# A change to a kernel

A Trainium2 kernel in raw Bass. Each change is traced through the code before it is run; then its result is given, and at the end why.

## The inputs

The reference program's inputs, by name, type and shape:

~~~text
x: float32 [8, 64, 512]
ctx_4096: float32 [8, 1601, 512]
mask_1x1xSxS2_ff0: float32 [1, 1, 64, 1601]
L0_xattn_q_proj_w: float32 [4096, 512]
L0_xattn_k_proj_w: float32 [1024, 512]
L0_xattn_v_proj_w: float32 [1024, 512]
L0_xattn_o_proj_w: float32 [512, 4096]
L0_xattn_q_norm_w: float32 [128]
L0_xattn_k_norm_w: float32 [128]
L0_attn_in_proj_w: float32 [10304, 512]
L0_attn_conv_weight: float32 [6144, 4]
L0_attn_conv_bias: float32 [6144]
L0_attn_dt_bias: float32 [64]
L0_attn_A_log: float32 [64]
L0_attn_D: float32 [64]
L0_attn_norm_weight: float32 [4096]
L0_attn_out_proj_w: float32 [512, 4096]
L0_ffn_route_w: float32 [8, 512]
L0_ffn_A: float32 [8, 16, 512]
L0_ffn_Bw: float32 [8, 512, 16]
~~~

## The kernel

This version passes the check below. Parts that the changes do not touch are left out, as marked.

~~~python
import concourse.bass as bass
from concourse import mybir
from contextlib import ExitStack
F32 = mybir.dt.float32
F16 = mybir.dt.float16
ALU = mybir.AluOpType
ACT = mybir.ActivationFunctionType
AX = mybir.AxisListType
P = 128
BATCH, TOK, HID = 8, 64, 512
KEYS = 1601
KC = HID // P
HEADS, KV_HEADS, HD = 32, 8, 128
REP = HEADS // KV_HEADS
QC = REP * TOK
KT = -(-KEYS // P)
TAIL = KEYS - (KT - 1) * P
KPAD = KT * P
CH = [(0, 400), (400, 400), (800, 400), (1200, KEYS - 1200)]
NCH = len(CH)
# ... lines 21 to 30 left out
def wait(eng, sem, value):
    if isinstance(value, int) and value <= 0:
        return
    eng.wait_ge(sem, value)
# ... lines 35 to 38 left out
def cross_attention(nc, ctxT, maskT, kv_parts, ctx_parts, q_hi, q_lo, q_stored, o_dram, out_proj, NB=BATCH):
    with ExitStack() as ctx:
        def sb(name, shape, dt):
            return ctx.enter_context(nc.sbuf_tensor(name, shape, dt))
        def pb(name, shape):
            return ctx.enter_context(nc.psum_tensor(name, shape, F32))
        def sem(name):
            return ctx.enter_context(nc.semaphore(name))
        U = KV_HEADS
        ctx_h, ctx_l = ctx_parts
        ctx_p = sb("ctx_p", [P, KC, PW], F32)
        w_h, w_l = kv_parts
        k_h = sb("k_h", [P, 2, KPAD], F16)
        k_l = sb("k_l", [P, 2, KPAD], F16)
        sq_f = sb("sq_f", [P, KPAD], F32)
        sq_h = sb("sq_h", [P, KPAD], F16)
        sq_l = sb("sq_l", [P, KPAD], F16)
        pick = sb("pick", [P, 4, KT * 4], F16)
        zr = sb("zr", [P, P], F32)
        v_h = sb("v_h", [P, 2, KT, 2 * HD], F16)
        v_l = sb("v_l", [P, 2, KT, 2 * HD], F16)
        S = sb("S", [P, 2, KT, QC], F32)
        p_h = sb("p_h", [P, 2, KT, QC], F16)
        p_l = sb("p_l", [P, 2, KT, QC], F16)
        mask = sb("mask", [P, KT, TOK], F32)
        qh = sb("qh", [P, 4, QC], F16)
        ql = sb("ql", [P, 4, QC], F16)
        o_st = sb("o_st", [P, 4, QC], F32)
# ... lines 67 to 70 left out
        psum_hl = sb("psum_hl", [P, 2, QC], F16)
        ones_h = sb("ones_h", [P, P], F16)
# ... lines 73 to 76 left out
        pF, pQ = out_proj.acc[0:3], out_proj.acc[3]
        pS = [pb(f"pS{i}", [P, 2, QC]) for i in range(2)]
        pO = [pb(f"pO{i}", [P, 2, QC]) for i in range(2)]
# ... lines 80 to 85 left out
        proj = sem("proj")
# ... lines 87 to 102 left out
        ph_ok = sem("ph_ok")
        pl_ok = sem("pl_ok")
        sum_ok = sem("sum_ok")
        pv_ok = sem("pv_ok")
        part_ok = sem("part_ok")
        den_ok = sem("den_ok")
        o_ok = sem("o_ok")
        o_stored = out_proj.o_stored
        HALF = [(0, 7), (7, KT)]
        VF = -(-KT // 2)
        LEAD = NCH + 3
        FILLS = U * NCH + U // 2 * VF
        def slot(s, i):
            return LEAD + (2 * NCH + VF) * (s // 2) + (NCH + VF - 3) * (s % 2) + i
        def keys_done(b, s):
            return FILLS * b + (slot(s - 1, NCH) if s else NCH)
        def values_done(b, s):
            return FILLS * b + slot(s - s % 2, NCH + VF - 3)
        CTX_USED = slot(U - 2, NCH + 4)
        def loop(eng, body):
            for b in range(NB):
                body(b, b % 2)
        def before(b, s, n):
# ... lines 126 to 128 left out
        def is_last(b):
            return isinstance(b, int) and b == NB - 1
# ... lines 131 to 133 left out
        def low(eng, b, s, h):
            u = U * b + s
            t0, t1 = HALF[h]
            wait(eng, ph_ok, 4 * u + 2 * h + 2)
            eng.tensor_tensor(p_l[:, s % 2, t0:t1, :], S[:, s % 2, t0:t1, :], p_h[:, s % 2, t0:t1, :],
                               ALU.subtract).then_inc(pl_ok, 1)
        def total(eng, b, s):
            u = U * b + s
            T = S[:, s % 2, :, :]
            wait(eng, pl_ok, 2 * (u + 1))
            eng.tensor_tensor(T[:, 0:6, :], T[:, 0:6, :], T[:, 6:12, :], ALU.add).then_inc(sum_ok, 1)
            wait(eng, sum_ok, 5 * u + 1)
            eng.tensor_tensor(T[:, 0:3, :], T[:, 0:3, :], T[:, 3:6, :], ALU.add).then_inc(sum_ok, 1)
            wait(eng, sum_ok, 5 * u + 2)
            eng.tensor_tensor(T[:, 0, :], T[:, 0, :], T[:, 1, :], ALU.add).then_inc(sum_ok, 1)
            eng.tensor_tensor(T[:, 2, :], T[:, 2, :], T[:, 12, :], ALU.add).then_inc(sum_ok, 1)
            wait(eng, sum_ok, 5 * u + 4)
            wait(eng, den_ok, u)
            eng.tensor_tensor(psum_hl[:, 0, :], T[:, 0, :], T[:, 2, :], ALU.add).then_inc(part_ok, 1)
            eng.tensor_tensor(psum_p[:, :], T[:, 0, :], T[:, 2, :], ALU.add).then_inc(sum_ok, 1)
            wait(eng, sum_ok, 5 * (u + 1))
            wait(eng, part_ok, 2 * u + 1)
            eng.tensor_tensor(psum_hl[:, 1, :], psum_p[:, :], psum_hl[:, 0, :], ALU.subtract).then_inc(part_ok, 1)
        @block.sync
        def _(sp):
            sp.wait_ge(consts, 5)
            sp.dma_start(mask[:, 0:KT - 1, :], maskT[0:(KT - 1) * P, :].rearrange("(t p) q -> p t q", p=P)).then_inc(mask_in, 16)
            sp.dma_start(mask[0:TAIL, KT - 1, :], maskT[(KT - 1) * P:KEYS, :]).then_inc(mask_in, 16)
# ... lines 162 to 165 left out
            def load_q(b, s):
                cols = slice(s * QC, (s + 1) * QC)
# ... lines 168 to 173 left out
            def store_pair(b, q):
                h = q % 2
                sp.wait_ge(o_ok, 2 * (U * b + 2 * q + 2))
                c = slice(2 * q * QC, (2 * q + 2) * QC)
                dst = o_dram[b] if isinstance(b, int) else o_dram.rearrange("b p n -> (b p) n")[bass.ds(b * P, P)]
                sp.dma_start(dst[:, c], o_st[:, 2 * h:2 * h + 2, :].rearrange("p u q -> p (u q)")).then_inc(o_stored[h], 16)
            def body(b, par):
                last = is_last(b)
                for s in range(U):
                    if s < NP and not last:
                        load_ctx(b + 1, s)
                    if last and s == 4:
                        sp.wait_ge(proj, FILLS * (b - 1) + CTX_USED)
                        sp.wait_ge(o_stored[0], 16 * (2 * b + 1))
                        out_proj.load(sp, 0)
                    if last and s == 6:
                        out_proj.load(sp, 1)
                    if last and s == 7:
# ... lines 192 to 197 stand in the diff
                        store_pair(b, s // 2 - 1)
                    if s < 4 or not last:
                        wait(sp, s_ok, 7 * (U * b + s + 1))
                        load_q(b + (s + 4) // U, (s + 4) % U)
            loop(sp, body)
            store_pair(NB - 1, U // 2 - 1)
        @block.tensor
        def _(pe):
            def split3(out, a, b, first, final):
                for j, (x, y) in enumerate(((a[0], b[0]), (a[0], b[1]), (a[1], b[0]))):
                    mm = pe.matmul(out, x, y, start=first and j == 0, stop=final and j == 2)
                return mm
            def key_fill(n, at, nb, par, head, i):
# ... lines 211 to 214 left out
                cols = slice(head * HD, (head + 1) * HD)
                for k in range(KC):
                    mm = split3(pF[at % 3][:, 0:w], (w_h[:, 0, k, cols], w_l[:, 0, k, cols]),
                                (ctx_h[par][:, k, c0:c0 + w], ctx_l[par][:, k, c0:c0 + w]), k == 0, k == KC - 1)
                mm.then_inc(proj, 1)
            def value_fill(n, at, par, job, f):
                wait(pe, fill_lo, n - 2)
                pair = job % (U // 2)
                cols = slice(pair * 2 * HD, (pair + 1) * 2 * HD)
                for t in range(2 * f, min(2 * f + 2, KT)):
                    m = min(P, KEYS - t * P)
                    for k in range(KC):
                        mm = split3(pF[at % 3][0:m, (t % 2) * 256:(t % 2) * 256 + 256],
                                    (ctx_h[par][:, k, t * P:t * P + m], ctx_l[par][:, k, t * P:t * P + m]),
                                    (w_h[:, 1, k, cols], w_l[:, 1, k, cols]), k == 0, k == KC - 1)
                mm.then_inc(proj, 1)
            def scores(b, s, p):
# ... lines 232 to 236 left out
                bank = pS[(s * 7 + p) % 2]
                for t in range(2 * p, min(2 * p + 2, KT)):
                    kk = slice(t * P, (t + 1) * P)
                    mm = split3(bank[:, t % 2, :], (k_h[:, s % 2, kk], k_l[:, s % 2, kk]),
                                (qh[:, s % 4, :], ql[:, s % 4, :]), True, True)
                mm.then_inc(s_ok, 1)
            def squares(b, s):
# ... lines 244 to 247 left out
                for n, part in enumerate((sq_h, sq_l)):
                    for t in range(KT):
                        c = t % 4
                        mm = pe.matmul(pQ[32 * c:32 * c + 32, 0:P], pick[:, t // 4, 0:32], part[:, t * P:(t + 1) * P],
                                       start=n == 0 and t < 4, stop=n == 1 and t >= KT - 4)
# ... lines 253 to 256 left out
            def turn_maxima(b, s):
                u = U * b + s
                wait(pe, mx_ok, u + 1)
                wait(pe, o_ok, 2 * (u - 1))
                for h in range(2):
                    mm = pe.transpose(pO[s % 2][:, 1, h * P:(h + 1) * P], mx[:, h * P:(h + 1) * P], ident[:, :])
                mm.then_inc(mt_ok, 1)
            def spread_maxima(b, s):
                wait(pe, top_ok, U * b + s + 1)
                for h in range(2):
                    mm = pe.transpose(pO[s % 2][:, 1, h * P:(h + 1) * P], top[:, h:h + 1].to_broadcast([P, P]), ident[:, :])
                mm.then_inc(mb_ok, 1)
            def values(b, s):
                u = U * b + s
                wait(pe, fill_lo, values_done(b, s))
                wait(pe, o_ok, 2 * (u - 1))
                bank = pO[s % 2]
                hv = slice((s % 2) * HD, (s % 2) * HD + HD)
                for t in range(KT):
                    for h in range(2):
                        if t == HALF[h][0]:
                            wait(pe, ph_ok, 4 * u + 2 * h + 2)
                            wait(pe, pl_ok, 2 * u + h + 1)
# ... lines 280 to 285 stand in the diff
                pe.matmul(pO[s % 2][:, 1, :], ones_h[:, :], psum_hl[:, 1, :], start=False, stop=True).then_inc(den_ok, 1)
            for i in range(NCH):
                key_fill(i, i, 0, 0, 0, i)
            for f in range(3):
                value_fill(NCH + f, NCH + f, 0, 0, f)
            pe.wait_ge(consts, 5)
            pe.wait_ge(idt, 2)
            squares(0, 0)
            turn_squares(0, 0)
            def body(b, par):
                for s in range(U):
                    ahead = not (is_last(b) and s == U - 1)
                    nb, head = b + (s + 1) // U, (s + 1) % U
                    earlier = before(b, s, 1)
                    def keys(i):
                        if ahead:
                            key_fill(FILLS * b + slot(s, i), slot(s, i), nb, (par + (s + 1) // U) % 2, head, i)
                    def vals(i):
                        if ahead and i < len(value_jobs(s)):
                            job, f = value_jobs(s)[i]
                            value_fill(FILLS * b + slot(s, NCH + i), slot(s, NCH + i), (par + job // (U // 2)) % 2, job, f)
                    def vals_earlier(i):
                        if earlier and i < len(value_jobs((s - 1) % U)):
                            eb, es = earlier
                            job, f = value_jobs(es)[i]
                            value_fill(FILLS * eb + slot(es, NCH + i), slot(es, NCH + i), (par - (1 if s == 0 else 0) + job // (U // 2)) % 2, job, f)
# ... lines 312 to 314 left out
                    if before(b, s, 2):
                        denominators(*before(b, s, 2))
# ... lines 317 to 321 left out
                    if not ahead:
                        pe.wait_ge(fill_lo, FILLS * NB)
                        out_proj.multiply(pe, 0, (0, 1))
# ... lines 325 to 327 left out
                    if not ahead:
                        pe.wait_ge(z_ok, U * NB)
                        out_proj.multiply(pe, 0, (2, 3))
# ... lines 331 to 333 left out
                    if earlier:
                        values(*earlier)
                    if not ahead:
                        out_proj.multiply(pe, 1, (0,))
                    turn_maxima(b, s)
                    if ahead:
                        squares(nb, head)
                    spread_maxima(b, s)
                    vals(1)
                    if ahead:
                        turn_squares(nb, head)
# ... lines 345 to 352 stand in the diff
                c0, w = PIECES[n]
                if n == 0:
                    wait(act, proj, FILLS * (b - 2) + CTX_USED)
                wait(act, ctx_in, 16 * (NP * (b - 1) + n + 1))
                act.activation(ctx_h[par][:, :, c0:c0 + w], ctx_p[:, :, 0:w], ACT.Copy, scale=S_CTX).then_inc(ctx_hi, 1)
            def key_fill(n, at, nb, head, i):
                u = U * nb + head
                c0, w = CH[i]
                bank = pF[at % 3]
                wait(act, proj, n + 1)
                if i == 0:
                    wait(act, s_ok, 7 * (u - 1))
                act.activation(k_h[:, head % 2, c0:c0 + w], bank[:, 0:w], ACT.Copy, scale=S_KV / (S_CTX * S_W))
                if i == 0:
                    wait(act, ss_ok, u)
                act.activation(sq_f[:, c0:c0 + w], bank[:, 0:w], ACT.Square, scale=S_SQ / (S_CTX * S_W))
                act.activation(sq_h[:, c0:c0 + w], bank[:, 0:w], ACT.Square, scale=S_SQ / (S_CTX * S_W)).then_inc(fill_hi, 1)
            def value_fill(n, at, b, job, f):
                wait(act, proj, n + 1)
                if f == 0:
                    wait(act, pv_ok, U * b + 2 * job - 2)
                tiles = min(2, KT - 2 * f)
                m = P if tiles == 2 else TAIL
                act.activation(v_h[0:m, job % 2, 2 * f:2 * f + tiles, :],
# ... lines 377 to 381 left out
            def exponentials(b, s, h):
                t0, t1 = HALF[h]
                wait(act, sub_ok, 2 * (U * b + s) + h + 1)
                act.activation(S[:, s % 2, t0:t1, :], S[:, s % 2, t0:t1, :], ACT.Exp, bias=lnb[:, 0:1]).then_inc(ph_ok, 1)
            def high(b, s, h):
                u = U * b + s
                t0, t1 = HALF[h]
                wait(act, pv_ok, u - 1)
                wait(act, ph_ok, 4 * u + 2 * h + 1)
                act.activation(p_h[:, s % 2, t0:t1, :], S[:, s % 2, t0:t1, :], ACT.Copy).then_inc(ph_ok, 1)
# ... lines 392 to 397 left out
            def body(b, par):
                last = is_last(b)
                for s in range(U):
                    ahead = not (last and s == U - 1)
                    nb, head = b + (s + 1) // U, (s + 1) % U
                    earlier = before(b, s, 1)
                    def keys(i):
                        if ahead:
                            key_fill(FILLS * b + slot(s, i), slot(s, i), nb, head, i)
                    def vals(i):
                        if ahead and i < len(value_jobs(s)):
                            job, f = value_jobs(s)[i]
                            value_fill(FILLS * b + slot(s, NCH + i), slot(s, NCH + i), b, job, f)
                    def vals_earlier(i):
                        if earlier and i < len(value_jobs((s - 1) % U)):
                            eb, es = earlier
                            job, f = value_jobs(es)[i]
                            value_fill(FILLS * eb + slot(es, NCH + i), slot(es, NCH + i), eb, job, f)
                    vals_earlier(2)
                    vals_earlier(3)
                    if earlier:
                        high(*earlier, 0)
# ... lines 420 to 423 left out
                    if earlier:
                        high(*earlier, 1)
                    if s < NP and not last:
                        ctx_split(b + 1, 1 - par, s)
                    if last and s in (5, 6):
                        out_proj.high(act, s - 5)
                    keys(2)
                    keys(3)
                    vals(0)
                    if ahead:
                        gather_squares(nb, head)
                    vals(1)
                    exponentials(b, s, 0)
            loop(act, body)
# ... lines 438 to 443 stand in the diff
            dve.memset(k_l[:, :, KEYS:KPAD], 0.0)
            dve.memset(sq_h[:, KEYS:KPAD], 0.0)
            dve.memset(sq_l[:, KEYS:KPAD], 0.0)
            dve.memset(pick[:, :, :], 0.0).then_inc(consts, 1)
            dve.wait_ge(consts, 1)
            for j in range(4):
# ... lines 450 to 452 left out
            dve.memset(ones_h[:, :], 1.0).then_inc(consts, 1)
            dve.memset(mask[:, KT - 1, :], NEG).then_inc(consts, 1)
            dve.memset(v_h[:, :, KT - 1, :], 0.0).then_inc(consts, 1)
            dve.memset(v_l[:, :, KT - 1, :], 0.0).then_inc(consts, 1)
# ... lines 457 to 466 left out
            def value_fill(n, at, job, f):
                dve.wait_ge(fill_hi, n + 1)
                tiles = min(2, KT - 2 * f)
                m = P if tiles == 2 else TAIL
                dve.scalar_tensor_tensor(out=v_l[0:m, job % 2, 2 * f:2 * f + tiles, :],
                                         in0=pF[at % 3][0:m, 0:256 * tiles].rearrange("p (t c) -> p t c", c=256),
                                         scalar=S_KV / (S_CTX * S_W), in1=v_h[0:m, job % 2, 2 * f:2 * f + tiles, :],
                                         op0=ALU.mult, op1=ALU.subtract).then_inc(fill_lo, 1)
            def norms(b, s):
                wait(dve, zt_ok, U * b + s + 1)
                dve.tensor_scalar(z[:, s % 2, :].rearrange("p (j c) -> p c j", c=4), pQ[:, P:2 * P].rearrange("p (c x) -> p c x", c=4)[:, :, 0:4], (S_KV * S_Q) ** 2 * HD * EPS, None, ALU.add).then_inc(z_ok, 1)
            def evacuate(b, s, p):
                u = U * b + s
                if p == 0:
                    wait(dve, rk_ok, u + 1)
                    wait(dve, sum_ok, 5 * (u - 1))
                wait(dve, s_ok, 7 * u + p + 1)
                bank = pS[(s * 7 + p) % 2]
                for t in range(2 * p, min(2 * p + 2, KT)):
                    ins = dve.scalar_tensor_tensor(
                        out=S[:, s % 2, t, :].rearrange("p (r q) -> p r q", r=REP),
                        in0=bank[:, t % 2, :].rearrange("p (r q) -> p r q", r=REP),
# ... lines 489 to 495 left out
            def overall(b, s):
                wait(dve, mt_ok, U * b + s + 1)
                dve.tensor_reduce(top[:, :], pO[s % 2][:, 1, :].rearrange("p (h c) -> p h c", h=2), AX.X, ALU.max).then_inc(top_ok, 1)
            def subtract(b, s, h):
                u = U * b + s
                if h == 0:
                    wait(dve, mb_ok, u + 1)
# ... lines 503 to 515 stand in the diff
            for i in range(NCH):
                key_fill(i, i, 0, i)
            for f in range(3):
                value_fill(NCH + f, NCH + f, 0, f)
            dve.wait_ge(mask_in, 32)
            def body(b, par):
                last = is_last(b)
                for s in range(U):
                    ahead = not (last and s == U - 1)
                    earlier = before(b, s, 1)
                    def keys(i):
                        if ahead:
                            key_fill(FILLS * b + slot(s, i), slot(s, i), (s + 1) % U, i)
                    def vals_earlier(i):
                        if earlier and i < len(value_jobs((s - 1) % U)):
                            eb, es = earlier
                            job, f = value_jobs(es)[i]
                            value_fill(FILLS * eb + slot(es, NCH + i), slot(es, NCH + i), job, f)
# ... lines 534 to 544 left out
                    if before(b, s, 2):
                        output(*before(b, s, 2))
# ... lines 547 to 553 left out
                    keys(3)
                    overall(b, s)
                    if s < NP and not last:
                        ctx_split(b + 1, 1 - par, s)
                    if last and s in (5, 6):
                        out_proj.low(dve, s - 5)
                    subtract(b, s, 0)
# ... lines 561 to 571 stand in the diff
                u = U * b + s
                c0, w = CH[i]
                wait(pool, fill_hi, n + 1)
                if i == 0:
                    wait(pool, ss_ok, u)
                pool.tensor_tensor(sq_l[:, c0:c0 + w], sq_f[:, c0:c0 + w], sq_h[:, c0:c0 + w], ALU.subtract).then_inc(sql_ok, 1)
            def power(b, s):
# ... lines 579 to 581 left out
                pool.tensor_tensor(rk[:, s % 2, 0:KT], z[:, s % 2, 0:KT], half[:, 0:KT], ALU.pow).then_inc(rk_ok, 1)
# ... lines 583 to 586 left out
            def body(b, par):
                last = is_last(b)
                for s in range(U):
                    ahead = not (last and s == U - 1)
                    nb, head = b + (s + 1) // U, (s + 1) % U
                    earlier = before(b, s, 1)
                    def squares(i):
                        if ahead:
                            low_squares(FILLS * b + slot(s, i), nb, head, i)
                    power(b, s)
                    if earlier:
                        low(pool, *earlier, 0)
                    squares(0)
                    squares(1)
                    if earlier:
                        low(pool, *earlier, 1)
                    squares(2)
                    squares(3)
                    if earlier:
                        total(pool, *earlier)
# ... lines 607 to 611 left out
TT = BATCH * TOK // P
ND = BATCH * TOK
# ... lines 614 to 623 left out
def split3(pe, out, a, b, first, final):
    for j, (x, y) in enumerate(((a[0], b[0]), (a[0], b[1]), (a[1], b[0]))):
        mm = pe.matmul(out, x, y, start=first and j == 0, stop=final and j == 2)
    return mm
class LayerNorm:
    def __init__(self, nc, ctx, tag, x, ident, eps, banks, out):
        self.nc, self.x, self.ident, self.eps, self.banks, self.out = nc, x, ident, eps, banks, out
        self.st = ctx.enter_context(nc.sbuf_tensor(f"{tag}_st", [P, TT, 6], F32))
        self.mv = ctx.enter_context(nc.sbuf_tensor(f"{tag}_mv", [P, TT, 2], F32))
        self.sd = ctx.enter_context(nc.sbuf_tensor(f"{tag}_sd", [P, TT], F32))
        self.rs = ctx.enter_context(nc.sbuf_tensor(f"{tag}_rs", [P, TT], F32))
        self.xn = ctx.enter_context(nc.sbuf_tensor(f"{tag}_xn", [P, TT, HID], F32))
        self.moments, self.std, self.rstd, self.normed, self.turned, self.done = [
            ctx.enter_context(nc.semaphore(f"{tag}_{name}"))
            for name in "moments std rstd normed turned done".split()]
        if len(out) == 2:
            self.high = ctx.enter_context(nc.semaphore(f"{tag}_high"))
    def vector(self, dve, x_in=None):
# ... lines 642 to 649 left out
        dve.reciprocal(self.rs[:, :], self.sd[:, :]).then_inc(self.rstd, 1)
# ... lines 651 to 661 left out
    def tile_normed(self, dve, t):
        dve.wait_ge(self.std, t + 1)
        dve.reciprocal(self.rs[:, t:t + 1], self.sd[:, t:t + 1]).then_inc(self.rstd, 1)
# ... lines 665 to 672 left out
    def tile_high(self, act, t):
        act.wait_ge(self.turned, t + 1)
        act.activation(self.out[0][:, :, t * P:(t + 1) * P], self.banks[t][:, :].rearrange("p (k c) -> p k c", k=KC),
                       ACT.Copy, scale=S_H).then_inc(self.high, 1)
    def tile_low(self, dve, t):
        th, tl = self.out
        cols = slice(t * P, (t + 1) * P)
        dve.wait_ge(self.high, t + 1)
        dve.scalar_tensor_tensor(out=tl[:, :, cols], in0=self.banks[t][:, :].rearrange("p (k c) -> p k c", k=KC), scalar=S_H,
                                 in1=th[:, :, cols], op0=ALU.mult, op1=ALU.subtract).then_inc(self.done, 1)
    def vector_turned(self, dve):
        for t in range(TT):
            bank = self.banks[t % len(self.banks)]
            cols = slice(t * P, (t + 1) * P)
            if len(self.out) == 1:
                dve.wait_ge(self.turned, t + 1)
                dve.tensor_copy(self.out[0][:, :, cols], bank[:, :].rearrange("p (k c) -> p k c", k=KC)).then_inc(self.done, 1)
            else:
                th, tl = self.out
                dve.wait_ge(self.high, t + 1)
                dve.scalar_tensor_tensor(out=tl[:, :, cols], in0=bank[:, :].rearrange("p (k c) -> p k c", k=KC), scalar=S_H,
# ... lines 694 to 697 left out
    def scalar_turned(self, act):
        if len(self.out) == 2:
            for t in range(TT):
                act.wait_ge(self.turned, t + 1)
                act.activation(self.out[0][:, :, t * P:(t + 1) * P], self.banks[t % len(self.banks)][:, :].rearrange("p (k c) -> p k c", k=KC),
                               ACT.Copy, scale=S_H).then_inc(self.high, 1)
# ... lines 704 to 715 left out
def queries(nc, x, wqT, norm_w, q_hi, q_lo, kvT, ctxT, kv_parts, ctx_parts, stored):
    with ExitStack() as ctx:
        def sb(name, shape, dt):
            return ctx.enter_context(nc.sbuf_tensor(name, shape, dt))
        def sem(name):
            return ctx.enter_context(nc.semaphore(name))
        GR = HEADS // 4
        xs = sb("q_x", [P, TT, HID], F32)
# ... lines 724 to 729 left out
        th = sb("q_th", [P, KC, ND], F16)
        tl = sb("q_tl", [P, KC, ND], F16)
        wst = sb("q_wst", [P, 2, KC, 512], F32)
        wh = sb("q_wh", [P, 2, KC, 512], F16)
        wl = sb("q_wl", [P, 2, KC, 512], F16)
# ... lines 735 to 740 left out
        kv_h, kv_l = kv_parts
# ... lines 742 to 745 left out
        ctx_h, ctx_l = [part[0] for part in ctx_parts]
        qh = sb("q_qh", [P, 2, BATCH, 4 * TOK], F16)
        ql = sb("q_ql", [P, 2, BATCH, 4 * TOK], F16)
# ... lines 749 to 795 left out
        def _(sp):
# ... lines 797 to 819 left out
            for g in range(3, GR):
# ... lines 821 to 824 left out
            store(sp, GR // 2 - 1, 1, stored[2])
        @block.gpsimd
        def _(pool):
            identity(pool, ident[:, :], idt)
            def body(pair, j):
                if not (isinstance(pair, int) and pair == GR // 2 - 1 and j == 1):
# ... lines 831 to 833 left out
        def _(pe):
# ... lines 835 to 844 left out
            def body(pair, j):
                g = 2 * pair + j
                wait(pe, w_lo, g + 1)
                for t in range(TT):
# ... lines 849 to 852 left out
                    for k in range(KC):
                        mm = split3(pe, pQ[t][:, :], (th[:, k, t * P:(t + 1) * P], tl[:, k, t * P:(t + 1) * P]),
                                    (wh[:, j, k, :], wl[:, j, k, :]), k == 0, k == KC - 1)
# ... lines 856 to 859 left out
            for t in range(TT - LAG, TT):
                turn(GR // 2 - 1, 1, t)
        @block.scalar
        def _(act):
            def high(pair, j, t):
                n = TT * (2 * pair + j) + t
                if t == 0:
                    wait(act, stored[j], 32 * pair)
                wait(act, t_ok, n + 1)
                if isinstance(pair, int) and pair == 0 and j == 0 and t == 0:
                    act.wait_ge(consts, 3)
                act.activation(qh[:, j, 2 * t:2 * t + 2, :].rearrange("p b c -> p (b c)"), pR[t % 2][:, :], ACT.Copy,
                               scale=nwp[:, 0:1]).then_inc(hi_ok, 1)
            def split(pair, j):
# ... lines 874 to 876 left out
                act.activation(wh[:, j, :, :], wst[:, j, :, :], ACT.Copy, scale=S_W).then_inc(w_hi, 1)
# ... lines 878 to 891 left out
            def body(pair, j):
                g = 2 * pair + j
                for t in range(TT):
                    if t == 2 and not (isinstance(g, int) and g == GR - 1):
# ... lines 896 to 899 left out
                    for h in range(4):
                        i = act.activation(sq[:, t % 2, h * HD:(h + 1) * HD], pQ[t][:, h * HD:(h + 1) * HD], ACT.Square,
# ... lines 902 to 904 left out
                    act.activation(sd[:, t % 2, :], ss[:, t % 2, :], ACT.Sqrt, bias=eps2[:, 0:1],
                                   scale=(S_H * S_W / S_Q) ** 2 / HD).then_inc(sd_ok, 1)
                    if earlier(pair, j, t):
                        high(*earlier(pair, j, t))
# ... lines 909 to 911 left out
            for t in range(TT - LAG, TT):
                high(GR // 2 - 1, 1, t)
        @block.vector
        def _(dve):
# ... lines 916 to 920 left out
            def split(pair, j):
                wait(dve, w_hi, 2 * pair + j + 1)
                dve.scalar_tensor_tensor(out=wl[:, j, :, :], in0=wst[:, j, :, :], scalar=S_W, in1=wh[:, j, :, :],
                                         op0=ALU.mult, op1=ALU.subtract).then_inc(w_lo, 1)
            def gap_split(kind, n):
                if kind == "W":
                    cols = slice(512 * (n % 2), 512 * (n % 2) + 512)
# ... lines 928 to 937 left out
            def low(pair, j, t):
                n = TT * (2 * pair + j) + t
                wait(dve, hi_ok, n + 1)
                dve.wait_ge(consts, 3)
                dve.scalar_tensor_tensor(out=ql[:, j, 2 * t:2 * t + 2, :].rearrange("p b c -> p (b c)"), in0=pR[t % 2][:, :], scalar=nwp[:, 0:1],
                                         in1=qh[:, j, 2 * t:2 * t + 2, :].rearrange("p b c -> p (b c)"),
                                         op0=ALU.mult, op1=ALU.subtract).then_inc(lo_ok, 1)
            def body(pair, j):
                g = 2 * pair + j
                for t in range(TT):
                    n = TT * g + t
                    if t == 2 and not (isinstance(g, int) and g == GR - 1):
                        split(pair + j, 1 - j)
                    wait(dve, sd_ok, n + 1)
                    dve.reciprocal(rs[:, t % 2, :], sd[:, t % 2, :]).then_inc(rs_ok, 1)
                    wait(dve, rs_ok, n + 1)
                    wait(dve, t_ok, n - TT + 1)
                    dve.tensor_tensor(qs[:, t, :].rearrange("p (h c) -> p h c", h=4),
                                      pQ[t][:, :].rearrange("p (h c) -> p h c", h=4),
                                      rs[:, t % 2, :].unsqueeze(2).to_broadcast([P, 4, HD]), ALU.mult).then_inc(qs_ok, 1)
                    if earlier(pair, j, t):
                        low(*earlier(pair, j, t))
# ... lines 960 to 962 left out
            for t in range(TT - LAG, TT):
                low(GR // 2 - 1, 1, t)
class OutputProjection:
    HS = 2
    GR = HEADS // HS
    GW = HS * TOK
    SLOTS = 4
    def __init__(self, nc, ctx, woT, o_dram, ctx_parts, kv_parts):
        self.woT, self.o_dram = woT, o_dram
        self.acc = [ctx.enter_context(nc.psum_tensor(f"p_acc{t}", [P, 512], F32)) for t in range(TT)]
        self.o_stored = [ctx.enter_context(nc.semaphore(f"o_stored{h}")) for h in range(2)]
        self.g_in = [ctx.enter_context(nc.semaphore(f"p_g_in{i}")) for i in range(self.SLOTS)]
        self.hi, self.lo, self.made = [ctx.enter_context(nc.semaphore("p_" + n)) for n in ("hi", "lo", "made")]
        HS, GW = self.HS, self.GW
        stage, parts = BATCH * GW * 2, HS * ND
        free_h, free_l = [part[0][:, :, :].rearrange("p k c -> p (k c)") for part in ctx_parts]
        keys_h, keys_l = [part[:, 0, :, :].rearrange("p k c -> p (k c)") for part in kv_parts]
        def staged(a):
            o, w = a[:, 0:stage].bitcast(F32), a[:, stage:2 * stage].bitcast(F32)
            return o.rearrange("p (b c) -> p b c", b=BATCH), w.rearrange("p (h c) -> p h c", h=HS)
        def operands(a):
# ... lines 984 to 1003 stand in the diff
        sp.dma_start(wst, self.woT[g * self.HS * P:(g + 1) * self.HS * P, :].rearrange("(h p) c -> p h c", p=P)).then_inc(self.g_in[i], 16)
    def high(self, act, g):
        i, turn = self.slot(g)
        ost, wst = self.st[i]
        oh, ol, wh, wl = self.parts[g % self.SLOTS]
        act.wait_ge(self.g_in[i], 32 * (turn + 1))
        wait(act, self.made, g + 1 - self.SLOTS)
        act.activation(oh.rearrange("p h (b q) -> p h b q", b=BATCH), ost.rearrange("p b (h q) -> p h b q", h=self.HS),
                       ACT.Copy, scale=S_O).then_inc(self.hi, 1)
        act.activation(wh, wst, ACT.Copy, scale=S_W).then_inc(self.hi, 1)
    def low(self, dve, g):
        ost, wst = self.st[self.slot(g)[0]]
        oh, ol, wh, wl = self.parts[g % self.SLOTS]
        dve.wait_ge(self.hi, 2 * g + 1)
        for h in range(self.HS):
            i = dve.scalar_tensor_tensor(out=ol[:, h, :].rearrange("p (b q) -> p b q", b=BATCH),
                                         in0=ost.rearrange("p b (h q) -> p h b q", h=self.HS)[:, h, :, :], scalar=S_O,
                                         in1=oh[:, h, :].rearrange("p (b q) -> p b q", b=BATCH), op0=ALU.mult, op1=ALU.subtract)
        i.then_inc(self.lo, 1)
        dve.wait_ge(self.hi, 2 * g + 2)
        dve.scalar_tensor_tensor(out=wl, in0=wst, scalar=S_W, in1=wh, op0=ALU.mult, op1=ALU.subtract).then_inc(self.lo, 1)
    def multiply(self, pe, g, tiles):
        oh, ol, wh, wl = self.parts[g % self.SLOTS]
        pe.wait_ge(self.lo, 2 * (g + 1))
        for t in tiles:
            cols = slice(t * P, (t + 1) * P)
            for h in range(self.HS):
                mm = split3(pe, self.acc[t][:, :], (oh[:, h, cols], ol[:, h, cols]), (wh[:, h, :], wl[:, h, :]),
                            g == 0 and h == 0, g == self.GR - 1 and h == self.HS - 1)
        if g == self.GR - 1 or g < self.GR - 2 and tiles[-1] == TT - 1:
            mm.then_inc(self.made, 1)
def output_projection(nc, start, proj, x, x1):
    with ExitStack() as ctx:
        proj.more(nc, ctx)
        xs = ctx.enter_context(nc.sbuf_tensor("p_x", [P, TT, HID], F32))
        x_in = ctx.enter_context(nc.semaphore("p_x_in"))
        added = ctx.enter_context(nc.semaphore("p_added"))
        GR = proj.GR
        banks = [ctx.enter_context(nc.psum_tensor(f"p_ln{t}", [P, 512], F32)) for t in range(TT)]
        root = ctx.enter_context(nc.sbuf_tensor("p_root", [P, 1], F32))
        ln = LayerNorm(nc, ctx, "pln", x1, start.ident[:, :], start.eps[:, 0:1], banks, (start.th, start.tl))
# ... lines 1045 to 1051 stand in the diff
                proj.load(sp, g)
            start.sync(sp)
# ... lines 1054 to 1060 stand in the diff
            act.activation(root[:, :], start.eps[:, 0:1], ACT.Sqrt)
            for t in range(TT):
                ln.tile_deviation(act, t)
# ... lines 1064 to 1070 stand in the diff
            def add(t):
                dve.wait_ge(proj.made, GR - 2 + t + 1)
                dve.scalar_tensor_tensor(out=x1[:, t, :], in0=proj.acc[t][:, :], scalar=1.0 / (S_O * S_W), in1=xs[:, t, :],
                                         op0=ALU.mult, op1=ALU.add).then_inc(added, 1)
                dve.wait_ge(added, t + 1)
                ln.tile_moments(dve, t)
            for t in range(TT):
                add(t)
                if t:
                    ln.tile_low(dve, t - 1)
                ln.tile_normed(dve, t)
            ln.tile_low(dve, TT - 1)
        @block.gpsimd
        def _(pool):
# ... lines 1085 to 1091 stand in the diff
                for g in (GR - 2, GR - 1):
                    proj.multiply(pe, g, (t,))
                if t:
                    ln.tile_turned(pe, t - 1)
            ln.tile_turned(pe, TT - 1)
class SsmStart:
    def __init__(self, nc, ctx, winG, wdtT, heads_par):
        def sb(name, shape, dt=F32):
            return ctx.enter_context(nc.sbuf_tensor("s_" + name, shape, dt))
# ... lines 1101 to 1103 left out
        self.after = sb("after", [P, P])
        self.eps = sb("eps", [P, 1])
        self.hp = sb("hp", [P, 2, SSM_HEADS])
        self.th, self.tl = [sb(n, [P, KC, ND], F16) for n in ("th", "tl")]
        self.wst, self.wh, self.wl = [sb(n, [P, KC, NIN * P], dt) for n, dt in (("wst", F32), ("wh", F16), ("wl", F16))]
        self.wdt, self.wdh, self.wdl = [sb(n, [P, KC, SSM_HEADS], dt) for n, dt in (("wdt", F32), ("wdh", F16), ("wdl", F16))]
# ... lines 1110 to 1112 left out
    def load(self, sp, w):
        sp.dma_start(self.wst[:, :, CW:], w[:, CW:].rearrange("(k p) c -> p k c", p=P)).then_inc(self.wB_in, 16)
        sp.dma_start(self.wst[:, :, 0:CW], w[:, 0:CW].rearrange("(k p) c -> p k c", p=P)).then_inc(self.wA_in, 16)
    def sync(self, sp):
        sp.dma_start(self.wdt[:, :, :], self.wdtT.rearrange("(k p) c -> p k c", p=P)).then_inc(self.wdt_in, 16)
        sp.dma_start(self.hp[:, :, :], self.heads_par).then_inc(self.hp_in, 16)
        self.load(sp, self.winG[0])
    def gpsimd(self, pool):
        ident, upto, after, idt = self.ident, self.upto, self.after, self.idt
# ... lines 1122 to 1135 left out
    def scalar(self, act):
        act.wait_ge(self.wdt_in, 16)
        act.activation(self.wdh[:, :, :], self.wdt[:, :, :], ACT.Copy, scale=S_W).then_inc(self.wdt_hi, 1)
        for c, w_in, w_hi in ((slice(CW, NIN * P), self.wB_in, self.wB_hi), (slice(0, CW), self.wA_in, self.wA_hi)):
            act.wait_ge(w_in, 16)
            act.activation(self.wh[:, :, c], self.wst[:, :, c], ACT.Copy, scale=S_W).then_inc(w_hi, 1)
    def vector(self, dve):
# ... lines 1143 to 1147 left out
        for c, w_hi, w_lo in ((slice(CW, NIN * P), self.wB_hi, self.wB_lo), (slice(0, CW), self.wA_hi, self.wA_lo)):
            dve.wait_ge(w_hi, 1)
            dve.scalar_tensor_tensor(out=self.wl[:, :, c], in0=self.wst[:, :, c], scalar=S_W, in1=self.wh[:, :, c],
                                     op0=ALU.mult, op1=ALU.subtract).then_inc(w_lo, 1)
def state_space_and_experts(nc, start, winG, woutG, params, x1, raT, bwT, out):
    with ExitStack() as ctx:
        def sb(name, shape, dt=F32):
            return ctx.enter_context(nc.sbuf_tensor(name, shape, dt))
        def sem(name):
            return ctx.enter_context(nc.semaphore("m_" + name))
        G = GROUPS
        ident, ones, upto, after, eps, hp = start.ident, start.ones, start.upto, start.after, start.eps, start.hp
        wst, wh, wl, wdh, wdl = start.wst, start.wh, start.wl, start.wdh, start.wdl
# ... lines 1161 to 1163 left out
        wost = sb("m_wost", [P, GCH, HID])
        woh = sb("m_woh", [P, 2, GCH, HID], F16)
        wol = sb("m_wol", [P, 2, GCH, HID], F16)
# ... lines 1167 to 1173 left out
        cv = sb("m_cv", [P, 2, ND])
        xq = sb("m_xq", [P, 2, BATCH, 2, TOK])
        bc = sb("m_bc", [P, 2, ND])
        gate = sb("m_gate", [P, 2, GCH, ND])
# ... lines 1178 to 1187 left out
        yh = sb("m_yh", [P, TT, GCH, P], F16)
        yl = sb("m_yl", [P, TT, GCH, P], F16)
# ... lines 1190 to 1194 left out
        fxn = sb("f_xn", [P, TT, HID])
        hT = sb("f_hT", [P, KC, ND])
        ra = sb("f_ra", [P, KC, NL])
        bw = sb("f_bw", [P, HID])
# ... lines 1199 to 1205 left out
        bank = [ctx.enter_context(nc.psum_tensor(f"m_b{i}", [P, 512], F32)) for i in range(4)]
        pI, pO = bank[0:3], bank[3]
# ... lines 1208 to 1220 left out
        out_bank = (pO, pI[1], pI[2], pI[0])
# ... lines 1222 to 1235 left out
        def _(sp):
            sp.dma_start(prm[:, :, :], params.rearrange("g p n -> p g n")).then_inc(par_in, 16)
            def load_A(g):
                wait(sp, wA_lo, g)
                w = winG[g] if isinstance(g, int) else winG.rearrange("g k c -> (g k) c")[bass.ds(g * HID, HID)]
# ... lines 1241 to 1262 left out
        def _(pool):
# ... lines 1264 to 1280 left out
            def low(g, t):
                wait(pool, yhi, TT * g + t + 1)
                pool.tensor_tensor(yl[:, t, :, :], y[:, t % 2, :, :], yh[:, t, :, :], ALU.subtract).then_inc(ylo, 1)
# ... lines 1284 to 1551 left out
        def _(act):
# ... lines 1553 to 1565 left out
            def split_A(g):
# ... lines 1567 to 1570 left out
                act.activation(wh[:, :, 0:CW], wst[:, :, 0:CW], ACT.Copy, scale=S_W).then_inc(wA_hi, 1)
            def split_B(g):
# ... lines 1573 to 1576 left out
                act.activation(wh[:, :, CW:], wst[:, :, CW:], ACT.Copy, scale=S_W).then_inc(wB_hi, 1)
# ... lines 1578 to 1595 left out
            def finish_conv(g, j):
# ... lines 1597 to 1599 left out
                if j < GCH:
                    act.activation(xq[:, j % 2, :, j // 2, :], cv[:, j % 2, :].rearrange("p (b q) -> p b q", b=BATCH), ACT.Silu).then_inc(silu, 1)
# ... lines 1602 to 1613 left out
            def high(g, t):
                wait(act, yg, TT * g + t + 1)
                wait(act, op, TT * (g - 1) + t + 1)
                act.activation(yh[:, t, :, :], y[:, t % 2, :, :], ACT.Copy).then_inc(yhi, 1)
# ... lines 1618 to 1731 left out
        def _(dve):
# ... lines 1733 to 1858 left out
            def normed(t):
                dve.wait_ge(x_std, t + 2)
                dve.reciprocal(frs[:, t:t + 1], fsd[:, t:t + 1]).then_inc(x_rstd, 1)
# ... lines 1862 to 1996 left out
def perceiver_block(nc, x, ctxT, maskT, wqT, wkT, wvT, woT, norm_w, winG, wdtT, woutG, params, heads_par, raT, bwT, out):
    q_hi = nc.dram_tensor("q_hi_scratch", [BATCH, P, HEADS * TOK], F16, kind="Internal").ap()
    q_lo = nc.dram_tensor("q_lo_scratch", [BATCH, P, HEADS * TOK], F16, kind="Internal").ap()
    o_dram = nc.dram_tensor("o_scratch", [BATCH, P, HEADS * TOK], F32, kind="Internal").ap()
    with ExitStack() as late:
        with ExitStack() as early:
            ctx_parts = [[early.enter_context(nc.sbuf_tensor(f"{n}{i}", [P, KC, KEYS + 3], F16, side="right")) for i in range(2)]
                         for n in ("ctx_h", "ctx_l")]
            kv_parts = [early.enter_context(nc.sbuf_tensor(n, [P, 2, KC, KV_HEADS * HD], F16, side="right")) for n in ("w_h", "w_l")]
            q_stored = [early.enter_context(nc.semaphore(f"q_stored{i}")) for i in range(3)]
            queries(nc, x, wqT, norm_w, q_hi, q_lo, (wkT, wvT), ctxT, kv_parts, ctx_parts, q_stored)
            proj = OutputProjection(nc, early, woT, o_dram, ctx_parts, kv_parts)
# ... lines 2009 to 2063 left out
~~~

## The check

Each version is built for the chip and then run in the instruction-level simulator with its race detector on. The run must end, and the outputs must be finite and agree with the reference within bounds. A version can fail by a data race, a semaphore race, a deadlock, NaN or inf, wrong values, a read of memory that it has not written, or a refusal by the build. The simulator fills memory that was never written with NaN and refuses most reads of bytes that still belong to an earlier tile. The race detector takes semaphore waits and drains, with what follows from them, as order. Queue order serves between TensorE's matmuls and transposes, except in the row-tile case below; on another engine it does not order a compute instruction's write after an earlier compute instruction's read, whatever the distance. It also counts as data races, when nothing orders them, two engines on one PSUM bank and 32-partition quadrant, reads included; two matmuls from different row tiles of one tiling mode into one bank and quadrant; and two Pool instructions in which different Q7 cores both read or both write the same 16 partitions, the cores being counted from each operand's start partition. A wait on an engine's compute instruction covers its earlier compute instructions. Most reads of SBUF or PSUM bytes last written under another tensor's name are refused, padding included.

## Change 1, to the kernel above

~~~diff
--- before.py
+++ after.py
@@ -192,6 +192,8 @@
                         sp.wait_ge(proj, keys_done(b, s))
                         out_proj.load(sp, 2)
                         out_proj.load(sp, 3)
+                        sp.wait_ge(o_stored[1], 16 * (2 * b + 1))
+                        out_proj.load(sp, 4)
                     if s == 1 and not (isinstance(b, int) and b == 0):
                         store_pair(b - 1, U // 2 - 1)
                     if s % 2 and s > 1:
@@ -280,6 +282,21 @@
                     mm = split3(bank[:, 0, :], (v_h[:, (s // 2) % 2, t, hv], v_l[:, (s // 2) % 2, t, hv]),
                                 (p_h[:, s % 2, t, :], p_l[:, s % 2, t, :]), t == 0, t == KT - 1)
                 mm.then_inc(pv_ok, 1)
+            def values_and_sums(b, s):
+                u = U * b + s
+                wait(pe, o_ok, 2 * u)
+                hv = slice((s % 2) * HD, (s % 2) * HD + HD)
+                for t0, t1 in HALF:
+                    h = HALF.index((t0, t1))
+                    wait(pe, ph_ok, 4 * u + 2 * h + 2)
+                    wait(pe, pl_ok, 2 * u + h + 1)
+                    for t in range(t0, t1):
+                        pv = split3(pO[s % 2][:, 0, :], (v_h[:, (s // 2) % 2, t, hv], v_l[:, (s // 2) % 2, t, hv]),
+                                    (p_h[:, s % 2, t, :], p_l[:, s % 2, t, :]), t == 0, t == KT - 1)
+                        pe.matmul(pO[1 - s % 2][:, 1, :], ones_h[:, :], p_h[:, s % 2, t, :], start=t == 0, stop=False)
+                        mm = pe.matmul(pO[1 - s % 2][:, 1, :], ones_h[:, :], p_l[:, s % 2, t, :], start=False, stop=t == KT - 1)
+                pv.then_inc(pv_ok, 1)
+                mm.then_inc(den_ok, 1)
             def denominators(b, s):
                 wait(pe, part_ok, 2 * (U * b + s + 1))
                 pe.matmul(pO[s % 2][:, 1, :], ones_h[:, :], psum_hl[:, 0, :], start=True, stop=False)
@@ -345,8 +362,8 @@
             loop(pe, body)
             denominators(NB - 1, U - 2)
             out_proj.multiply(pe, 1, (1, 2, 3))
-            values(NB - 1, U - 1)
-            denominators(NB - 1, U - 1)
+            values_and_sums(NB - 1, U - 1)
+            out_proj.multiply(pe, 2, range(TT))
         @block.scalar
         def _(act):
             def ctx_split(b, par, n):
@@ -438,6 +455,9 @@
             high(NB - 1, U - 1, 0)
             exponentials(NB - 1, U - 1, 1)
             high(NB - 1, U - 1, 1)
+            act.wait_ge(proj, FILLS * NB)
+            for g in (2, 3):
+                out_proj.high(act, g)
         @block.vector
         def _(dve):
             dve.memset(k_h[:, :, KEYS:KPAD], 0.0)
@@ -503,13 +523,14 @@
                 t0, t1 = HALF[h]
                 v = S[:, s % 2, t0:t1, :]
                 dve.tensor_tensor(v, v, pO[s % 2][:, 1, :].unsqueeze(1).to_broadcast([P, t1 - t0, QC]), ALU.subtract).then_inc(sub_ok, 1)
-            def output(b, s):
+            def output(b, s, sums=None):
                 u = U * b + s
                 wait(dve, den_ok, u + 1)
                 bank = pO[s % 2]
+                sums = sums or bank
                 if s % 2 == 0:
                     wait(dve, o_stored[s // 2 % 2], 16 * (2 * b + s // 4))
-                dve.reciprocal(o_st[:, s % 4, :], bank[:, 1, :]).then_inc(o_ok, 1)
+                dve.reciprocal(o_st[:, s % 4, :], sums[:, 1, :]).then_inc(o_ok, 1)
                 dve.wait_ge(o_ok, 2 * u + 1)
                 dve.scalar_tensor_tensor(out=o_st[:, s % 4, :], in0=bank[:, 0, :], scalar=1.0 / S_KV, in1=o_st[:, s % 4, :],
                                          op0=ALU.mult, op1=ALU.mult).then_inc(o_ok, 1)
@@ -561,11 +582,11 @@
             loop(dve, body)
             subtract(NB - 1, U - 1, 1)
             output(NB - 1, U - 2)
-            dve.wait_ge(sum_ok, 5 * (U * NB - 1))
             for h in range(2):
                 low(dve, NB - 1, U - 1, h)
-            total(dve, NB - 1, U - 1)
-            output(NB - 1, U - 1)
+            for g in (2, 3):
+                out_proj.low(dve, g)
+            output(NB - 1, U - 1, pO[U % 2])
         @block.gpsimd
         def _(pool):
             def low_squares(n, b, s, i):
@@ -984,20 +1005,24 @@
             return [a[:, i * parts:(i + 1) * parts].rearrange("p (h c) -> p h c", h=HS) for i in range(2)]
         self.st = [staged(free_h), staged(keys_h), staged(keys_l)]
         rest = free_h[:, 2 * stage:]
+        values = [part[:, 1, :, :].rearrange("p k c -> p (k c)") for part in kv_parts]
         self.parts = [operands(free_l) + operands(free_l[:, 2 * parts:4 * parts]),
                       operands(free_l[:, 4 * parts:6 * parts]) + operands(rest)]
+        self.parts += [operands(v) + operands(v[:, 2 * parts:4 * parts]) for v in values]
     def more(self, nc, ctx):
         HS, GW = self.HS, self.GW
         self.st.append((ctx.enter_context(nc.sbuf_tensor("p_ost", [P, BATCH, GW], F32))[:, :, :],
                         ctx.enter_context(nc.sbuf_tensor("p_wst", [P, HS, HID], F32))[:, :, :]))
-        for i in (2, 3):
-            self.parts.append([ctx.enter_context(nc.sbuf_tensor(f"p_{n}{i}", [P, HS, w], F16))[:, :, :]
-                               for n, w in (("oh", ND), ("ol", ND), ("wh", HID), ("wl", HID))])
     def slot(self, g):
-        return (0, g) if g < 2 else ((g - 1) % self.SLOTS, (g - 1) // self.SLOTS + (1 if (g - 1) % self.SLOTS == 0 else 0))
+        if g < 2:
+            return 0, g
+        if g < 4:
+            return g - 1, 0
+        i = (0, 3, 1, 2)[g % self.SLOTS]
+        return i, g // self.SLOTS + (1, 0, 0, -1)[i]
     def load(self, sp, g):
         i, turn = self.slot(g)
-        before = g - 1 if g < 2 else g - self.SLOTS
+        before = g - 1 if g < 2 else 1 if g == 4 else g - self.SLOTS
         wait(sp, self.lo, 2 * (before + 1))
         ost, wst = self.st[i]
         sp.dma_start(ost, self.o_dram[:, :, g * self.GW:(g + 1) * self.GW].rearrange("b p c -> p b c")).then_inc(self.g_in[i], 16)
@@ -1045,7 +1070,9 @@
         block = ctx.enter_context(nc.Block())
         @block.sync
         def _(sp):
-            for g in range(4, GR):
+            for g in range(5, GR):
+                if g == GR // 2:
+                    sp.wait_ge(proj.o_stored[0], 16 * BATCH * KV_HEADS // 4)
                 if g == 3 * GR // 4:
                     for h in range(2):
                         sp.wait_ge(proj.o_stored[h], 16 * BATCH * KV_HEADS // 4)
@@ -1054,7 +1081,7 @@
             sp.dma_start(xs[:, :, :], x.rearrange("(t p) c -> p t c", p=P)).then_inc(x_in, 16)
         @block.scalar
         def _(act):
-            for g in range(2, GR):
+            for g in range(4, GR):
                 proj.high(act, g)
             start.scalar(act)
             act.wait_ge(start.cst, 1)
@@ -1064,7 +1091,7 @@
                 ln.tile_high(act, t)
         @block.vector
         def _(dve):
-            for g in range(2, GR):
+            for g in range(4, GR):
                 proj.low(dve, g)
             start.vector(dve)
             dve.wait_ge(x_in, 16)
@@ -1085,7 +1112,7 @@
             start.gpsimd(pool)
         @block.tensor
         def _(pe):
-            for g in range(2, GR - 2):
+            for g in range(3, GR - 2):
                 proj.multiply(pe, g, range(TT))
             pe.wait_ge(start.idt, 2)
             for t in range(TT):
~~~

### Trace

1. Hunks in order.
- sync, last batch, s=7: wait on `o_stored[1]`, then `load(sp, 4)`.
- PE: new `values_and_sums`, using pO[0], pO[1], `pv_ok`, `den_ok`.
- PE tail: it replaces `values`+`denominators` for unit 63; `multiply(pe, 2, range(TT))` is added.
- ACT tail: wait `proj`, `high` for g=2,3.
- DVE `output`: optional `sums` bank.
- DVE tail: the `sum_ok` wait and `total` go; `low` for g=2,3 comes; the last output reads `pO[U % 2]`.
- `OutputProjection`: parts[2], parts[3] move into `kv_parts[...][:, 1]`; `slot` and `load` are remapped.
- Projection block: sync starts at g=5 with a wait at g=8; ACT and DVE start at 4, PE at 3.

2. Constants: FILLS = 8·4+4·7 = 60, FILLS·NB = 480, GR = 16, GW = 128, stage = 2048, parts = 1024. One value half holds 4·1024 = 4096 fp16 elements per partition. `operands(v) + operands(v[:, 2 * parts:4 * parts])` takes 0..2048 and 2048..4096, which is exact. parts[0..3] all exist before `more`, and SBUF use falls.

3. Load 4. Group 4 reads o_dram columns 512..640. `store_pair(b, q)` writes 512q..512q+512, so this is q=1, on `o_stored[1]`. In batch 7 q=1 is issued at s=5, and q=3 only after the loop. When the wait for 16·15 = 240 stands, exactly 15 stores have been issued on that semaphore: 14 from batches 0..6 (batch 6's q=3 at s=1) and this one. A full count of 240 therefore means all 15 landed. Groups 5, 6 and 7 lie in the same columns and are issued later by sync.

4. Does load 4 overwrite staging in use? `slot(4)`: i = (0,3,1,2)[0] = 0, turn = 1+1 = 2. Slot 0 last held g=1, and `before` = 1 waits `lo` >= 4. That increment is DVE's last read of the slot, and DVE had waited `hi` >= 4, so ACT's reads are covered too. DVE makes it at s=6 from load 1, also sync s=6, so sync does not block itself at s=7.

5. Slot sequence by hand:
- Slot 0: g=0,1,4,8,12 with turns 0,1,2,3,4.
- Slot 1: g=2,6,10,14 with turns 0..3.
- Slot 2: g=3,7,11,15 with turns 0..3.
- Slot 3: g=5,9,13; g=5 gives 5//4−1 = 0, then 1, 2.
Every turn is the preceding one plus one, so `32 * (turn + 1)` matches the two DMAs per load. For g=6, `before`=2 is the last user of slot 1; for g=8 it is 4; for g=9 it is 5. For g=5, `before`=1 is harmless because slot 3 is new. No slot has two loads in flight, so a partial DMA count cannot meet the wait, as the Trainium skill warns in "DMA: Bandwidth & Descriptors".

6. Later columns: g=8..11 need q=2, whose final count on `o_stored[0]` is 16 stores, 256. `16 * BATCH * KV_HEADS // 4` = 256. g=12..15 keep the wait on both.

7. Are the value weights still read when ACT writes parts[2]? `value_fill` on PE reads w_h[:, 1] and w_l[:, 1]. ACT waits `proj` >= 480, the last fill, and PE's wait for `fill_lo` at FILLS·NB shows that count is reached. The wait covers earlier PE matmuls. DVE's writes of ol and wl follow `hi` >= 5 and 6, thus follow the same wait. For g=3 the values are 7 and 8.

8. Inputs for high(2): `g_in[1]` >= 32 comes from load 2 at sync s=7, on the key half already released by `keys_done(7, 7)` = 420+56 = 476. `slot(7−1, 4)` = 7+45+4 = 56 confirms it. The `made` waits for g=2,3 are −1 and 0 and are skipped.

9. `values_and_sums(7, 7)`: u=63, waits `o_ok` >= 126. That is the second increment of output(7, 6). DVE issues subtract(7, 7, 1) before it, so reads of maxima in pO[1] and of values and sums in pO[0] are over. Values go to pO[1][:, 0], sums to pO[0][:, 1].

10. Do the two interleaved groups clear each other's bits? Each `pb` [P, 2, 256] F32 is 2 KiB, one bank. "PSUM — Partial Sum Buffer" in the Trainium skill limits a `first_mm` clear to one bank and the written quadrants. The sums start once in pO[0], the values once in pO[1]; the other columns of pO[0] are finished and read. Nothing is lost.

11. The dropped `wait(pe, fill_lo, values_done)` needed 420+slot(6, 5) = 477; PE already waited 480 in the body at s=7. p_h and p_l of each half are awaited: ph_ok 254 and 256, pl_ok 127 and 128.

12. Does the sum have the old value? Before, ones times the high and low parts of the total over 13 tiles; now ones times p_h plus ones times p_l per tile, where p_l = S − p_h. All 128 partitions and all 13 tiles enter both forms, and the masked tail enters both alike. Accumulation is fp32.

13. The removed `sum_ok` >= 315 wait also kept DVE's `pl_ok` increments behind Pool's. Can DVE's increment at 63 meet a wait meant for unit 62? DVE first runs output(7, 6), which waits `den_ok` >= 63. PE's denominators(7, 6) waits `part_ok` >= 126, the last instruction of Pool's total(7, 6), after its lows. PE's pl_ok waits for unit 62 are earlier in PE order. The ordering remains by this chain. Nothing printed waits for sum_ok 320 or part_ok 128; the evacuation wait reaches 5·62 = 310.

14. p_l[:, 1] rewritten by DVE: unit 61's PE reads are covered through ACT's `pv_ok` >= 62 before ph_ok.

15. Increments: `pv.then_inc(pv_ok, 1)` sits on the last value matmul, followed by two sums matmuls; `mm` raises den_ok to 64. The skill states matmuls complete in program order, so den_ok covers both banks. Output(7, 7) reads values from pO[1] and sums from pO[8 % 2] = pO[0], matching `1 - s % 2` = 0. `sums or bank` picks the handle passed. PE next writes only acc[0..3], the pF and pQ banks, so no bank is shared with DVE's read.

16. Deadlock check at the tail. DVE: output(7, 6), lows, out lows 2 and 3, output(7, 7). PE: denominators(7, 6), multiply 1, values_and_sums, multiply 2. Values_and_sums needs only output(7, 6) and the lows; multiply 2 needs `lo` >= 6, which DVE supplies without PE's help. ACT's highs need sync's loads, and those need `lo` >= 4 and store q=1. No cycle. Sync's last store needs o_ok 128, which follows den_ok 64.

17. `made`: g=0 (2,3) gives 1, g=1 (1,2,3) gives 2, g=2 gives 3, g=3..13 reach 14; the last group gives 15..18, as `GR - 2 + t + 1` asks. high(4) waits 1 before reusing parts[0]; high(6) waits 3, after multiply 2 has read parts[2]. PE's range(3, 14) skips none.

18. Weighing: no fault was found. The riskiest access is ACT's write of parts[2] over the value weights, closed by `act.wait_ge(proj, FILLS * NB)`. Next is the sums group in pO[0], closed by `wait(pe, o_ok, 2 * u)`. The remaining doubt is attaching `pv_ok` to an instruction that is not the newest. The forecast is that the version passes.

Verdict before the run: it passes the check (chance of passing: 85 in 100).

### Result

The version passed the check.

## Why change 1 passed

A near version failed with a data race:

~~~text
RaceCondition: Single-core race (core 0)
READ(o_scratch) without proper synchronization with prior op WRITE(o_scratch) that updates o_stored0 to 256, but this READ only waited on o_stored0 >= 240. Both are SDMA packets (numbered per (queue, engine) ring, over the whole run, in the order their producers registered them): prior is packets on HWDGE queue of SP (qSPDynamicHW) engines 0,1,2,3,4,5,6,7,8,9,10,11,12,13,14,15 (#242 on engine 0); current is packets on HWDGE queue of SP (qSPDynamicHW) engines 0,1,2,3,4,5,6,7,8,9,10,11,12,13,14,15 (#250 on engine 0): same ring (engine 0), but no packet from #242 up to (not including) #250 carrie [cut]
[cut]
~~~

From that version to this one:

~~~diff
--- before.py
+++ after.py
@@ -193,4 +193,5 @@
                         out_proj.load(sp, 2)
                         out_proj.load(sp, 3)
+                        sp.wait_ge(o_stored[1], 16 * (2 * b + 1))
                         out_proj.load(sp, 4)
                     if s == 1 and not (isinstance(b, int) and b == 0):
@@ -1071,4 +1072,6 @@
         def _(sp):
             for g in range(5, GR):
+                if g == GR // 2:
+                    sp.wait_ge(proj.o_stored[0], 16 * BATCH * KV_HEADS // 4)
                 if g == 3 * GR // 4:
                     for h in range(2):
~~~

`load(sp, g)` reads `o_dram` columns that `store_pair` wrote, and its own `wait(sp, self.lo, ...)` is there to free the staging slot. The easiest break is therefore a load that outruns a store.

Groups 8 to 11 read columns 1024 to 1535. Pair q=2 of batch 7 wrote them, and its completion takes `o_stored[0]` to 16·16 = 256. The line at `if g == GR // 2:` waits for 256.

The near version lacks that line. Its sync queue had waited only for `16 * (2 * b + 1)` = 240, before `load(sp, 0)`. The message states this pair: a write that updates o_stored0 to 256, a read that waited for 240. The numbers fit if each DMA counts once: q=2 store #242, q=3 store 243, loads 5, 6 and 7 take 244 to 249, and load 8 starts at #250. The exact group is thus likely, since the message names none.

The near version also lacks the wait before `load(sp, 4)`. That load reads q=1's columns, whose store ends at `o_stored[1]` = 240. The shown message does not report this read.

The deciding rule comes from the message and from "DMA: Bandwidth & Descriptors": one queue or ring does not order a DMA read after an earlier DMA write. The full completion count does.

On a chip. No chip run of this version is shown, and a pass in the simulator leaves that open.

The trace in hindsight. The forecast was right. Steps 3 and 6 decided it: they matched groups 4 to 7 with q=1 at 240 and groups 8 to 11 with q=2 at 256, the second being what the near version violated.

Step 11 is false: "needed 420+slot(6, 5) = 477". `values_done` uses `slot(s - s % 2, NCH + VF - 3)`, so slot(6, 8) = 7 + 45 + 8 = 60 and the value is 480. PE's wait for `FILLS * NB` = 480 still covers it exactly.

Step 16 is false where it says that the loads behind ACT's highs need `lo` >= 4 and store q=1. Those highs are for g=2 and 3, and for these `before` is -2 and -1, so `wait` returns at once. Only load 4, issued after them, waits for both. DVE's `lo` >= 6 also rests on earlier PE work, through `den_ok` 63 and `proj` 480. That work precedes multiply 2 in PE order, so there is still no cycle.

Step 18 ranked the write over the value weights as riskiest; the near run points to the DRAM reads instead. The pass settles, for the checker, its doubt about `pv_ok` on an instruction that is not the newest.

To carry over. When loads from a DRAM scratch are moved earlier or regrouped across blocks, map each load's columns to the store that wrote them and require a wait from which that store's completion follows; a shared queue alone gives no such order, and a wait that frees the staging buffer need not.
